# A change to a kernel

A Trainium2 kernel in raw Bass. Each change is traced through the code before it is run; then its result is given, and at the end why.

## The inputs

From the reference program:

~~~python
kernel_name = 'mk_seq_postln_d1_jaxref_r8_c61703'
_drawn_inputs = setup_inputs
def setup_inputs(seed: int=0):
    np.random.seed(seed)
    _w = jnp.asarray
    def _L0_attn_setup():
        import jax, jax.numpy as jnp
        import numpy as np
        D_MODEL = 256
        N_HEADS = 16
        HEAD_DIM = D_MODEL // N_HEADS
        ROPE_THETA = 10000.0
        BATCH = 2
        SEQ_LEN = 256
        def _apply_rope(x):
            S = x.shape[2]
            inv_freq = 1.0 / ROPE_THETA ** (jnp.arange(0, HEAD_DIM, 2, dtype=jnp.float32) / HEAD_DIM)
            t = jnp.arange(S, dtype=jnp.float32)
            freqs = jnp.outer(t, inv_freq)
            cos = jnp.cos(freqs)
            sin = jnp.sin(freqs)
            x1 = x[..., 0::2]
            x2 = x[..., 1::2]
            rot = jnp.stack([x1 * cos - x2 * sin, x1 * sin + x2 * cos], axis=-1)
            return rot.reshape(x.shape)
        key = jax.random.key(seed)
        ks = jax.random.split(key, 5)
        scale = 1.0 / np.sqrt(D_MODEL)
        x = jax.random.normal(ks[0], (BATCH, SEQ_LEN, D_MODEL), dtype=jnp.float32)
        Wq = jax.random.normal(ks[1], (D_MODEL, D_MODEL), dtype=jnp.float32) * scale
        Wk = jax.random.normal(ks[2], (D_MODEL, D_MODEL), dtype=jnp.float32) * scale
        Wv = jax.random.normal(ks[3], (D_MODEL, D_MODEL), dtype=jnp.float32) * scale
        Wo = jax.random.normal(ks[4], (D_MODEL, D_MODEL), dtype=jnp.float32) * scale
        return {'x': x, 'Wq': Wq, 'Wk': Wk, 'Wv': Wv, 'Wo': Wo}
    _L0_attn_in = _L0_attn_setup()
    def _L0_ffn_setup():
        import jax, jax.numpy as jnp
        import numpy as np
        def _sparsify_2to4(h):
            B, S, I = h.shape
            g = h.reshape(B, S, I // 4, 4)
            a = jnp.abs(g)
            _, idx = jax.lax.top_k(a, 2)
            pos = jnp.arange(4)
            mask = (pos == idx[..., 0:1]) | (pos == idx[..., 1:2])
            return (g * mask.astype(g.dtype)).reshape(B, S, I)
        key = jax.random.key(seed)
        k1, k2, k3, k4 = jax.random.split(key, 4)
        B, S, H, I = (4, 256, 256, 1024)
        x = jax.random.normal(k1, (B, S, H), dtype=jnp.float32)
        w_gate = jax.random.normal(k2, (H, I), dtype=jnp.float32) / np.sqrt(H)
        w_up = jax.random.normal(k3, (H, I), dtype=jnp.float32) / np.sqrt(H)
        w_down = jax.random.normal(k4, (I, H), dtype=jnp.float32) / np.sqrt(I)
        return {'x': x, 'w_gate': w_gate, 'w_up': w_up, 'w_down': w_down}
    _L0_ffn_in = _L0_ffn_setup()
    _d = {'L0_attn_x': _L0_attn_in['x'], 'L0_attn_Wq': _L0_attn_in['Wq'], 'L0_attn_Wk': _L0_attn_in['Wk'], 'L0_attn_Wv': _L0_attn_in['Wv'], 'L0_attn_Wo': _L0_attn_in['Wo'], 'L0_ffn_w_gate': _L0_ffn_in['w_gate'], 'L0_ffn_w_up': _L0_ffn_in['w_up'], 'L0_ffn_w_down': _L0_ffn_in['w_down']}
    _x0 = _d['L0_attn_x']
    _d['L0_attn_x'] = jax.random.normal(jax.random.fold_in(jax.random.key(seed), 1), (8, 512, 256), dtype=_x0.dtype)
    del _x0
    return _d
def setup_inputs(seed=0):
    import zlib
    import numpy as np
    out = dict(_drawn_inputs(seed))
    spreads = {}
    factors = {}
    for name, (base, spread) in spreads.items():
        noise = np.random.default_rng([zlib.crc32(name.encode()), seed]).standard_normal(out[name].shape)
        drawn = base * np.exp(spread * noise) if base else spread * noise
        out[name] = jnp.asarray(drawn.astype(out[name].dtype))
    for name, factor in factors.items():
        out[name] = (out[name] * factor).astype(out[name].dtype)
    return out
~~~

## The kernel

This version passes the check below. Parts that the changes do not touch are left out, as marked.

~~~python
from contextlib import ExitStack
import concourse.bass as bass
from concourse import mybir
f32 = mybir.dt.float32
f32r = mybir.dt.float32r
bf16 = mybir.dt.bfloat16
ALU = mybir.AluOpType
ACT = mybir.ActivationFunctionType
AX = mybir.AxisListType
P = 128
B, S, D = 8, 512, 256
H, DH = 16, 16
I = 1024
NT = S // P
NC = D // P
HH = H // 2
EPS = 1e-5
NEG = -1e30
G4 = 4
NG = H // G4
ROWS = 64
ROWS_MAX = 3 * DH
ROWS_EXP = 3 * DH + 2
SLOTS = 20
STEPS = 20
FILLS = 20
Q3, Q02, Q1 = range(3)
FILL_KIND = [(0, Q3), (0, Q02), (1, Q3), (1, Q02), (0, Q1)]
FILL_AT = -25
WTILE = [0, 2, 1, 3]
WIN = 3
FIRST = {Q3: 9, Q02: 2, Q1: 6}
MISC = [
# ... lines 34 to 37 left out
T_PART = [0, 2, 1, 3]
V_FIRST, V_LAST = 0, 3
PV_FIRST_AT, PV_REST_AT = 3, 6
ROPE_AT = [-49, -49, -48, -47, -47, -46, -45, -45, -44, -44, -43, -43]
SPLIT_AT = [-54, -53]
QUARTER_AT = [-32, -30, -25, -20]
ROPE_2_AT = [-4, -4, -4, -2, -2, -1, 0, 1, 2, 3, 4, 5]
QUARTER_2 = [-31, -31, -25, -20]
PROLOGUE = (
# ... lines 47 to 54 left out
LN_AT = [47, 48]
G_FROM, G_TO = -5, SLOTS * (B - 1) + 51
WARM_FROM, WARM, WARM_END = SLOTS * (B - 1), 2, 24
def slot_of(op, b, i):
    if (op, b, i) in PROLOGUE or (b == 0 and op == "T"):
        return None
    at = next(at for o, n, at in MISC if (o, n) == (op, i))
    if b == 2:
        at = AT_2.get((op, i), at)
    return SLOTS * b + at
def batch_at(g, at):
    b, r = divmod(g - at, SLOTS)
    return b if r == 0 and 0 <= b < B else None
def batches_of(g, op, i, later=0):
    return [b for b in range(B) if slot_of(op, b, i) == g - later]
def misc_at(g):
    return [(op, b, i) for op, i, _ in MISC for b in batches_of(g, op, i)]
def bank_uses():
    order = [x for x in PROLOGUE if x[0] != "F"] + [x for g in range(G_FROM, G_TO) for x in misc_at(g)]
    return {x: (n % 3, n // 3 + 1) for n, x in enumerate(order)}
USES = bank_uses()
def wait_apart(engine, spare, semaphore, value):
    engine.wait_ge(semaphore, value)
    if not isinstance(value, int):
        engine.sem_inc(spare, 1)
class Shared:
    def __init__(self, nc, ctx):
        def sb(name, shape, dt=f32):
            return ctx.enter_context(nc.sbuf_tensor(name, shape, dt))
        def stack(pair):
            flat = pair[:].rearrange("p l c k q -> p (l c k q)")
            return flat.rearrange("p (hh n) -> p hh n", n=S)
# ... lines 87 to 91 left out
        self.y_sb = sb("y_sb", [P, NT, D])
        self.x1_out = ctx.enter_context(nc.semaphore("x1_out"))
# ... lines 94 to 96 left out
        self.weights_in = ctx.enter_context(nc.semaphore("ffn_weights_in"))
        self.xr_in = ctx.enter_context(nc.semaphore("xr_in"))
        self.w_parts = ctx.enter_context(nc.semaphore("w_parts"))
    def xr(self):
        return self.xh0[:].rearrange("p c n -> p (c n)").rearrange("p (t d) -> p t d", d=D).bitcast(f32)
    def halves(self):
        return [self.v_sb0[:].rearrange("p t h c -> p t (h c)"), self.qk_rot[:]]
    def raw_weights(self):
        gate, up = [h.rearrange("p (c n) m -> p c (n m)", c=NC) for h in self.halves()]
        down = [t[:].rearrange("p a n -> p (a n)") for t in (self.xT_sb, self.qk_raw)]
        return [gate, up, *down]
def attention_phase(nc, x, xT, wqkvT, woT, cos, sin, ffn_weights, q_parts, k_parts, x1, shared):
    ctx = ExitStack()
    with ctx:
        def sb(name, shape, dt=f32):
            return ctx.enter_context(nc.sbuf_tensor(name, shape, dt))
        def sem(name):
            return ctx.enter_context(nc.semaphore(name))
# ... lines 115 to 123 left out
        mhalf = sb("mhalf", [P, NT])
# ... lines 125 to 149 left out
        y_sb = shared.y_sb
        stats = sb("stats", [P, NT, 6])
        meanvar = sb("meanvar", [P, NT, 2])
        vare = sb("vare", [P, NT])
        rstd = sb("rstd", [P, NT])
        mrstd = sb("mrstd", [P, NT])
        mx_ps = ctx.enter_context(nc.psum_tensor("mx_ps", [P, 2, S], f32))
        ex_ps = ctx.enter_context(nc.psum_tensor("ex_ps", [P, 2, S], f32))
        pv_ps = ctx.enter_context(nc.psum_tensor("pv_ps", [P, S], f32))
        mi_ps = [ctx.enter_context(nc.psum_tensor(f"mi_ps{i}", [P, S], f32)) for i in range(3)]
# ... lines 160 to 162 left out
        const_s = sem("const_s")
# ... lines 164 to 192 left out
        stat = sem("stat")
        mv = sem("mv")
        rs = sem("rs")
        ln = sem("ln")
        x1_out = shared.x1_out
        PER_SPILL, PER_STACK, PER_NM = 4 * 16, 8 * 16, 4 * 16
        PV_PER, MASKS, LN_PER = 2 * NG, 4 * NG, 4
        def bank_of(op, b, i):
            return mi_ps[USES[op, b, i][0]]
        def wait_made(engine, op, b, i):
            bank, use = USES[op, b, i]
            engine.wait_ge(mi_full[bank], use)
        def made(op, b, i):
            return mi_full[USES[op, b, i][0]]
        def wait_evacuated(engine, op, b, i):
            bank, use = USES[op, b, i]
            engine.wait_ge(mi_ev[bank], use)
        def evacuated(op, b, i):
            return mi_ev[USES[op, b, i][0]]
        fourfold = [prob0[:].rearrange("p g n -> p (g n)"), prob13[:].rearrange("p g n -> p (g n)"),
                    oT_sb[0][:].rearrange("p g n -> p (g n)"), v_sb[1][:].rearrange("p t h c -> p (t h c)")]
        def rotated(b):
            return oT_sb[1] if b == 1 else qk_rot
        def fill_banks(b, f):
            return ex_ps if b == 0 and f % 2 else mx_ps
# ... lines 218 to 260 left out
            def load_xT(b):
                sp.wait_ge(x_split, 2 * b)
                sp.dma_start(xT_sb[:], xT[b].rearrange("(c p) n -> p c n", p=P)).then_inc(xT_in, 16)
# ... lines 264 to 295 left out
            def load_x(b):
                if b > 0:
                    sp.wait_ge(x1_out, 16 * b)
                sp.dma_start(y_sb[:], x[b].rearrange("(t p) d -> p t d", p=P)).then_inc(x_in, 16)
            def store_x1(b):
                sp.wait_ge(ln, NT * (b + 1))
                sp.dma_start(x1[b].rearrange("(t p) d -> p t d", p=P), y_sb[:]).then_inc(x1_out, 16)
            def load_ffn_weights():
                sp.wait_ge(pv_done, PV_PER * (B - 1))
                for dst, src in zip(shared.raw_weights(), ffn_weights):
                    sp.dma_start(dst, src).then_inc(shared.weights_in, 16)
                sp.wait_ge(x1_out, 16)
                sp.dma_start(shared.xr(), x1[0].rearrange("(t p) d -> p t d", p=P)).then_inc(shared.xr_in, 16)
# ... lines 309 to 352 left out
            def split_high(b):
                pool.wait_ge(xT_in, 16 * (b + 1))
                if b >= 2:
                    wait_made(pool, "V", b - 2, V_LAST)
                nc.gpsimd.tensor_scalar(xh[b % 2][:], xT_sb[:], 1.0, None, ALU.mult).then_inc(x_split, 1)
            def split_low(b):
                pool.wait_ge(x_split, 2 * b + 1)
                nc.gpsimd.tensor_tensor(xl[b % 2][:], xT_sb[:], xh[b % 2][:].bitcast(f32),
                                        ALU.subtract).then_inc(x_split, 1)
            def keep_causal(block, n):
                nc.gpsimd.affine_select(out=block, in_=block, compare_op=ALU.is_ge, fill=0.0, base=0,
                                        pattern=[[0, n], [1, P]], channel_multiplier=-1).then_inc(masked, 1)
# ... lines 365 to 375 left out
            def layer_norm(b):
                pool.wait_ge(mv, NT * (b + 1))
                if b > 0:
                    pool.wait_ge(ln, NT * b)
                nc.gpsimd.tensor_scalar(vare[:], meanvar[:, :, 1], EPS, None, ALU.add).then_inc(rs, 1)
                pool.wait_ge(rs, LN_PER * b + 1)
                nc.gpsimd.tensor_tensor(rstd[:], vare[:], mhalf[:], ALU.pow).then_inc(rs, 1)
                pool.wait_ge(rs, LN_PER * b + 2)
                nc.gpsimd.tensor_tensor(mrstd[:], meanvar[:, :, 0], rstd[:], ALU.mult).then_inc(rs, 1)
                pool.wait_ge(rs, LN_PER * b + 3)
                nc.gpsimd.tensor_scalar(mrstd[:], mrstd[:], -1.0, None, ALU.mult).then_inc(rs, 1)
# ... lines 387 to 416 left out
            def ev_qk(b, t):
                wait_made(act, "QK", b, t)
                if NT * b + t >= 2:
                    act.wait_ge(rope, 3 * (NT * b + t - 2) + 2)
                nc.scalar.activation(qk_raw[:, t % 2, :], bank_of("QK", b, t)[:], ACT.Copy).then_inc(
                    evacuated("QK", b, t), 1)
# ... lines 423 to 446 left out
            def high_replica(i):
                wait_made(act, "R", 0, i)
                if i >= 4:
                    wait_evacuated(act, "R", 0, i - 4)
                nc.scalar.activation(part_h[:, i % 4, :], bank_of("R", 0, i)[:], ACT.Copy).then_inc(rep_h, 1)
# ... lines 452 to 465 left out
            def ev_nm(b):
                wait_made(act, "nm", b, 0)
                if b > 0:
                    act.wait_ge(nm_dma, PER_NM * b)
                nc.scalar.activation(nmaxT_h[:], bank_of("nm", b, 0)[0:H, :], ACT.Copy).then_inc(nm_h, 1)
            def high_aT(b, c):
                wait_made(act, "aT", b, c)
                if b > 0:
                    wait_made(act, "Wo", b - 1, 1)
                nc.scalar.activation(aT_h[:, c, :], bank_of("aT", b, c)[:], ACT.Copy).then_inc(aT_hs, 1)
# ... lines 476 to 484 left out
            def ev_oT(b, j):
                act.wait_ge(pv_done, PV_PER * b + 2 * j + 2)
                if j == 0 and b > 1:
                    for t in range(NT):
                        wait_made(act, "O", b - 2, t)
                nc.scalar.activation(oT_sb[b % 2][:, j, :], pv_ps[:], ACT.Copy).then_inc(oT_ev, 1)
            def apply_norm(b, u):
                act.wait_ge(rs, LN_PER * (b + 1))
                for t in (2 * u, 2 * u + 1):
                    nc.scalar.activation(y_sb[:, t, :], y_sb[:, t, :], ACT.Identity, bias=mrstd[:, t:t + 1],
                                         scale=rstd[:, t:t + 1]).then_inc(ln, 1)
# ... lines 496 to 606 left out
            def low_aT(b, c):
                dve.wait_ge(aT_hs, NC * b + c + 1)
                nc.vector.tensor_tensor(aT_l[:, c, :], bank_of("aT", b, c)[:], aT_h[:, c, :].bitcast(f32),
                                        ALU.subtract).then_inc(evacuated("aT", b, c), 1)
            def residual(b, u):
                wait_made(dve, "Wo", b, u)
                dve.wait_ge(x_in, 16 * (b + 1))
                y = y_sb[:, 2 * u:2 * u + 2, :]
                nc.vector.tensor_tensor(y, bank_of("Wo", b, u)[:].rearrange("p (t d) -> p t d", t=2), y,
                                        ALU.add).then_inc(evacuated("Wo", b, u), 1)
            def statistics(b, u):
                wait_evacuated(dve, "Wo", b, u)
                if b > 0:
                    dve.wait_ge(mv, NT * b)
                for t in (2 * u, 2 * u + 1):
                    nc.vector.bn_stats(stats[:, t, :], y_sb[:, t, :]).then_inc(stat, 1)
            def mean_and_variance(b):
                for t in range(NT):
                    dve.wait_ge(stat, NT * b + t + 1)
                    if b > 0:
                        dve.wait_ge(rs, LN_PER * b)
                    nc.vector.bn_aggr(meanvar[:, t, :], stats[:, t, :]).then_inc(mv, 1)
# ... lines 629 to 682 left out
            def start_bank(op, b, i):
                bank, use = USES[op, b, i]
                if use > 1:
                    pe.wait_ge(mi_ev[bank], use - 1)
                return mi_ps[bank]
            def three_terms(out, lh, ll, rh, rl):
                terms = [(a, r, c) for c in range(NC) for a, r in ((lh, rh), (lh, rl), (ll, rh))]
                for n, (a, r, c) in enumerate(terms):
                    last = nc.tensor.matmul(out, a(c), r(c), start=n == 0, stop=n == len(terms) - 1)
                return last
# ... lines 693 to 821 left out
            def pv_product(b, j, kt, probs):
                for g in range(G4):
                    last = nc.tensor.matmul(pv_ps[32 * g:32 * g + 32, P * kt:], v_sb[b % 2][:, kt, G4 * j + g, :],
                                            probs(g), start=kt == 0, stop=kt == 2, skip_group_check=True)
                return last
# ... lines 827 to 834 left out
            def pv_rest(b, j):
                pe.wait_ge(masked, MASKS * b + 4 * j + 4)
                pv_product(b, j, 1, lambda g: prob13[:, g, 0:3 * P])
                pv_product(b, j, 3, lambda g: prob13[:, g, 3 * P:])
                pv_product(b, j, 2, lambda g: prob2[:, 2 * (g % 2) + g // 2, :]).then_inc(pv_done, 1)
            def stay_warm(n):
                pe.wait_ge(mx_read, FILLS * B)
                for _ in range(n):
                    nc.tensor.matmul(mx_ps[:, 0, :], wqkv_h[:, 0, 0:P], wqkv_h[:, 0, 0:S], start=True, stop=True)
# ... lines 844 to 883 left out
            stay_warm(WARM_END)
NK = I // P
HALVES = NK // 4
CMP = 10
HIGHS = 2 * HALVES
LN_STEPS = 4
DOWN_AFTER = {5: (0,), 6: (1,), 7: (2, 3)}
XT_AFTER = {1: 0, 5: 1}
def ffn_phase(nc, x1, out, shared):
    ctx = ExitStack()
    with ctx:
        def sb(name, shape, dt=f32):
            return ctx.enter_context(nc.sbuf_tensor(name, shape, dt))
        def sem(name):
            return ctx.enter_context(nc.semaphore(name))
        def ps(name, shape):
            return ctx.enter_context(nc.psum_tensor(name, shape, f32))
        wg_h, wg_l, wu_h, wu_l = [pair[:, part] for pair in (shared.gate, shared.up) for part in range(2)]
        wd_h, wd_l = [sb(n, [P, NK, D], f32r) for n in ("wd_h", "wd_l")]
        ident = shared.ident
        mhalf = sb("mhalf2", [P, NT])
        xr = shared.xr()
        xh = [sb(f"x1h{i}", [P, NC, S], f32r) for i in range(2)]
        xl = [sb(f"x1l{i}", [P, NC, S], f32r) for i in range(2)]
        h = shared.halves()
        g_sb = shared.qk_raw
        y_sb = [shared.xT_sb[:].rearrange("p c (t d) -> p (c t) d", d=D), shared.y_sb[:]]
        mag = sb("mag", [P, 4, S])
        ext = sb("ext", [P, 4, S])
        win = sb("win", [P, 2, 2, S], bf16)
        lim = sb("lim", [P, 4, S], bf16)
        hm_h = [sb(f"hm_h{i}", [P, NK, S], f32r) for i in range(2)]
        hm_l = [sb(f"hm_l{i}", [P, NK, S], f32r) for i in range(2)]
        stats = sb("stats2", [P, NT, 6])
        vare = sb("vare2", [P, NT])
        meanvar = [sb(f"meanvar2_{i}", [P, NT, 2]) for i in range(2)]
        rstd = [sb(f"rstd2_{i}", [P, NT]) for i in range(2)]
        mrstd = [sb(f"mrstd{i}", [P, NT]) for i in range(2)]
        g_ps = [ps(f"g_ps{i}", [P, S]) for i in range(2)]
        u_ps = [ps(f"u_ps{i}", [P, S]) for i in range(2)]
        d_ps = [ps(f"d_ps{i}", [P, S]) for i in range(2)]
        x_ps = ps("x_ps", [P, S])
        w_high = sem("f_w_high")
        w_low = sem("f_w_low")
        const_s = sem("f_const")
        xr_in = shared.xr_in
        y_in = sem("y_in")
        xt_done = sem("xt_done")
# ... lines 932 to 936 left out
        h_s = sem("h_s")
        mag_s = sem("mag_s")
        cmp_s = sem("cmp_s")
        hm_hs = sem("hm_hs")
        hm_ls = [sem(f"hm_ls{a}") for a in range(HALVES)]
        d_done = sem("d_done")
        res = sem("f_res")
        stat = sem("f_stat")
        mv = sem("f_mv")
        rs = sem("f_rs")
        ln = sem("f_ln")
        y_out = sem("y_out")
        spare_pool, spare_dve, spare_sp = sem("f_spare_pool"), sem("f_spare_dve"), sem("f_spare_sp")
        def down_bank(b, t):
            if isinstance(b, int) and b == B - 1:
                return (d_ps[0], d_ps[1], g_ps[0], g_ps[1])[t][:]
            return d_ps[t % 2][:]
        def x_bank(b, c):
            return (d_ps[0] if isinstance(b, int) and b == 0 and c == 1 else x_ps)[:]
        block = ctx.enter_context(nc.Block())
        @block.sync
        def _(sp):
            def load_xr(b):
                sp.wait_ge(xt_done, NC * b)
                sp.dma_start(xr, x1[b].rearrange("(t p) d -> p t d", p=P)).then_inc(xr_in, 16)
            def load_y(b, par):
                sp.dma_start(y_sb[par], x1[b].rearrange("(t p) d -> p t d", p=P)).then_inc(y_in, 16)
            def iteration(b, par, X=True, Dn=True):
                if Dn and not (isinstance(b, int) and b == B - 1):
                    sp.wait_ge(y_in, 16 * (b + 1))
                    load_y(b + 1, 1 - par)
                if X:
                    load_xr(b + 3)
                if Dn:
                    sp.wait_ge(ln, NT * (b + 1))
                    sp.dma_start(out[b].rearrange("(t p) d -> p t d", p=P), y_sb[par]).then_inc(y_out, 16)
                    wait_apart(sp, spare_sp, y_out, 16 * (b + 1))
            load_xr(1)
            sp.wait_ge(shared.x1_out, 16 * B)
            sp.wait_ge(w_low, 2)
            load_y(0, 0)
            iteration(-1, 1, Dn=False)
            with sp.Fori(0, 2) as i:
                iteration(2 * i, 0)
                iteration(2 * i + 1, 1)
            iteration(4, 0)
            for b in range(5, B):
                iteration(b, b % 2, X=False)
        @block.gpsimd
        def _(pool):
            nc.gpsimd.memset(mhalf[:], -0.5).then_inc(const_s, 1)
            pool.wait_ge(const_s, 1)
            def low_hm(b, par):
                pool.wait_ge(hm_hs, HIGHS * b + 2)
                nc.gpsimd.tensor_tensor(hm_l[par][:, 0:4, :], h[0][:], hm_h[par][:, 0:4, :].bitcast(f32),
                                        ALU.subtract).then_inc(hm_ls[0], 1)
            def layer_norm(b, par):
                wait_apart(pool, spare_pool, mv, NT * (b + 1))
                nc.gpsimd.tensor_scalar(vare[:], meanvar[par][:, :, 1], EPS, None, ALU.add).then_inc(rs, 1)
                pool.wait_ge(rs, LN_STEPS * b + 1)
                nc.gpsimd.tensor_tensor(rstd[par][:], vare[:], mhalf[:], ALU.pow).then_inc(rs, 1)
                pool.wait_ge(rs, LN_STEPS * b + 2)
                nc.gpsimd.tensor_tensor(mrstd[par][:], meanvar[par][:, :, 0], rstd[par][:], ALU.mult).then_inc(rs, 1)
                wait_apart(pool, spare_pool, rs, LN_STEPS * b + 3)
                nc.gpsimd.tensor_scalar(mrstd[par][:], mrstd[par][:], -1.0, None, ALU.mult).then_inc(rs, 1)
            low_hm(0, 0)
            with pool.Fori(0, 3) as i:
                low_hm(2 * i + 1, 1)
                layer_norm(2 * i, 0)
                low_hm(2 * i + 2, 0)
                layer_norm(2 * i + 1, 1)
            low_hm(7, 1)
            layer_norm(6, 0)
            layer_norm(7, 1)
        @block.scalar
        def _(act):
            raw = shared.raw_weights()
            def high_down(a):
                nc.scalar.activation(wd_h[:, 4 * a:4 * a + 4, :].rearrange("p k d -> p (k d)"), raw[2 + a],
                                     ACT.Copy).then_inc(w_high, 1)
            def high_x(b, c, par):
                act.wait_ge(xt_done, NC * b + c + 1)
                nc.scalar.activation(xh[par][:, c, :], x_bank(b, c), ACT.Copy).then_inc(xt_h, 1)
            def silu(b, k):
                act.wait_ge(g_done, NK * b + k + 1)
                if not (isinstance(b, int) and b == 0 and k < 2):
                    act.wait_ge(h_s, NK * b + k - 1)
                nc.scalar.activation(g_sb[:, k % 2, :], g_ps[k % 2][:], ACT.Silu).then_inc(silu_s, 1)
            def magnitude(b, a):
                act.wait_ge(h_s, NK * b + 4 * a + 4)
                if not (isinstance(b, int) and b == 0 and a == 0):
                    act.wait_ge(cmp_s, CMP * (HALVES * b + a - 1) + 3)
                nc.scalar.activation(mag[:], h[a][:], ACT.Abs).then_inc(mag_s, 1)
            def high_hm(b, a, par):
                for r in range(2):
                    act.wait_ge(cmp_s, CMP * (HALVES * b + a) + 9 + r)
                    nc.scalar.activation(hm_h[par][:, 4 * a + 2 * r:4 * a + 2 * r + 2, :], h[a][:, 2 * r:2 * r + 2, :],
                                         ACT.Copy).then_inc(hm_hs, 1)
            def apply_norm(b, par):
                act.wait_ge(rs, LN_STEPS * (b + 1))
                for t in range(NT):
                    nc.scalar.activation(y_sb[par][:, t, :], y_sb[par][:, t, :], ACT.Identity, bias=mrstd[par][:, t:t + 1],
                                         scale=rstd[par][:, t:t + 1]).then_inc(ln, 1)
            def iteration(b, par, G=True, X=True, Dn=True, norm=True):
                if G:
                    for k in range(NK):
                        silu(b + 1, k)
                        if norm and k == 2:
                            apply_norm(b - 1, 1 - par)
                        if X and k in XT_AFTER:
                            high_x(b + 2, XT_AFTER[k], par)
                        if k == 3 and Dn:
                            high_hm(b, 1, par)
                        if k == 4:
                            magnitude(b + 1, 0)
                        if k == 7:
                            high_hm(b + 1, 0, 1 - par)
                            magnitude(b + 1, 1)
                else:
                    high_hm(b, 1, par)
                    apply_norm(b - 1, 1 - par)
            for c in range(NC):
                high_x(0, c, 0)
            for a in range(HALVES):
                high_down(a)
            act.wait_ge(w_low, 2)
            iteration(-1, 1, Dn=False, norm=False)
            iteration(0, 0, norm=False)
            with act.Fori(0, 2) as i:
                iteration(2 * i + 1, 1)
                iteration(2 * i + 2, 0)
            iteration(5, 1)
            iteration(6, 0, X=False)
            iteration(7, 1, G=False, X=False)
            apply_norm(7, 1)
        @block.vector
        def _(dve):
            raw = shared.raw_weights()
            def low_down(a):
                dve.wait_ge(w_high, 1 + a)
                nc.vector.tensor_tensor(wd_l[:, 4 * a:4 * a + 4, :].rearrange("p k d -> p (k d)"), raw[2 + a],
                                        wd_h[:, 4 * a:4 * a + 4, :].rearrange("p k d -> p (k d)").bitcast(f32),
                                        ALU.subtract).then_inc(w_low, 1)
            def low_x(b, c, par):
                dve.wait_ge(xt_h, NC * b + c + 1)
                nc.vector.tensor_tensor(xl[par][:, c, :], x_bank(b, c), xh[par][:, c, :].bitcast(f32),
                                        ALU.subtract).then_inc(xt_l, 1)
            def product(b, k):
                dve.wait_ge(silu_s, NK * b + k + 1)
                dve.wait_ge(u_done, NK * b + k + 1)
                if k % 4 == 0 and not (isinstance(b, int) and b == 0):
                    dve.wait_ge(hm_ls[k // 4], (1 + k // 4) * b)
                nc.vector.tensor_tensor(h[k // 4][:, k % 4, :], u_ps[k % 2][:], g_sb[:, k % 2, :],
                                        ALU.mult).then_inc(h_s, 1)
            def compare(b, a, q):
                base = CMP * (HALVES * b + a)
                m = mag[:].rearrange("p (r e) n -> p r e n", r=2)
                if q == 0:
                    dve.wait_ge(mag_s, HALVES * b + a + 1)
                    if not (isinstance(b, int) and b == 0 and a == 0):
                        dve.wait_ge(cmp_s, base)
                    nc.vector.tensor_tensor(ext[:, 1:3, :], m[:, :, 0], m[:, :, 1], ALU.max).then_inc(cmp_s, 1)
                    nc.vector.tensor_tensor(ext[:, 0:4:3, :], m[:, :, 0], m[:, :, 1], ALU.min).then_inc(cmp_s, 1)
                elif q == 1:
                    nc.vector.tensor_tensor(win[:, :, 0], m[:, :, 0], m[:, :, 1], ALU.is_ge).then_inc(cmp_s, 1)
                    dve.wait_ge(cmp_s, base + 3)
                    nc.vector.tensor_scalar(win[:, :, 1], win[:, :, 0], -1.0, 1.0, ALU.mult,
                                            ALU.add).then_inc(cmp_s, 1)
                    nc.vector.tensor_tensor(lim[:, 0:2, :], ext[:, 0:2, :], ext[:, 2:4, :],
                                            ALU.is_ge).then_inc(cmp_s, 1)
                    dve.wait_ge(cmp_s, base + 5)
                    nc.vector.tensor_scalar(lim[:, 2:4, :], lim[:, 0:2, :], -1.0, 1.0, ALU.mult,
                                            ALU.add).then_inc(cmp_s, 1)
                elif q == 2:
                    dve.wait_ge(cmp_s, base + 6)
                    nc.vector.tensor_tensor(win[:], win[:], lim[:, 1:3, None, :].broadcast_to([P, 2, 2, S]),
                                            ALU.min).then_inc(cmp_s, 1)
                    dve.wait_ge(cmp_s, base + 7)
                    nc.vector.tensor_tensor(win[:], win[:], lim[:, 0:4:3, None, :].broadcast_to([P, 2, 2, S]),
                                            ALU.max).then_inc(cmp_s, 1)
                else:
                    dve.wait_ge(cmp_s, base + 8)
                    for r in range(2):
                        nc.vector.tensor_tensor(h[a][:, 2 * r:2 * r + 2, :], h[a][:, 2 * r:2 * r + 2, :],
                                                win[:, r], ALU.mult).then_inc(cmp_s, 1)
            def low_hm(b, par):
                for r in range(2):
                    k = 4 + 2 * r
                    dve.wait_ge(hm_hs, HIGHS * b + 3 + r)
                    nc.vector.tensor_tensor(hm_l[par][:, k:k + 2, :], h[1][:, 2 * r:2 * r + 2, :],
                                            hm_h[par][:, k:k + 2, :].bitcast(f32), ALU.subtract).then_inc(hm_ls[1], 1)
            def residual(b, t, par):
                dve.wait_ge(d_done, NT * b + t + 1)
                if t == 0:
                    dve.wait_ge(y_in, 16 * (b + 1))
                nc.vector.tensor_tensor(y_sb[par][:, t, :], down_bank(b, t)[:, 0:D], y_sb[par][:, t, :], ALU.add).then_inc(res, 1)
            def statistics(b, t, par):
                dve.wait_ge(res, NT * b + t + 1)
                nc.vector.bn_stats(stats[:, t, :], y_sb[par][:, t, :]).then_inc(stat, 1)
            def residual_and_statistics(b, t, par):
                residual(b, t, par)
                if t:
                    statistics(b, t - 1, par)
                if t == NT - 1:
                    statistics(b, t, par)
                    for n in range(NT):
                        wait_apart(dve, spare_dve, stat, NT * b + n + 1)
                        nc.vector.bn_aggr(meanvar[par][:, n, :], stats[:, n, :]).then_inc(mv, 1)
            def iteration(b, par, G=True, X=True, Dn=True):
                if G:
                    for k in range(NK):
                        if k == 4 and Dn:
                            low_hm(b, par)
                        product(b + 1, k)
                        if X and k in XT_AFTER:
                            low_x(b + 2, XT_AFTER[k], par)
                        if k < 3 and Dn:
                            compare(b, 1, k + 1)
                        if k >= 4:
                            compare(b + 1, 0, k - 4)
                        if Dn and k in DOWN_AFTER:
                            for t in DOWN_AFTER[k]:
                                residual_and_statistics(b, t, par)
                    compare(b + 1, 1, 0)
                else:
                    for q in range(1, 4):
                        compare(b, 1, q)
                    low_hm(b, par)
                    for t in range(NT):
                        residual_and_statistics(b, t, par)
            for c in range(NC):
                low_x(0, c, 0)
            for a in range(HALVES):
                low_down(a)
# ... lines 1171 to 1177 left out
        def _(pe):
            def project(b, k, par):
# ... lines 1180 to 1182 left out
                for dst, wh, wl, read, inc in ((g_ps, wg_h, wg_l, silu_s, g_done), (u_ps, wu_h, wu_l, h_s, u_done)):
                    if not first:
                        pe.wait_ge(read, NK * b + k - 1)
                    n = 0
                    for c in range(NC):
# ... lines 1188 to 1190 left out
                            n += 1
                    last.then_inc(inc, 1)
            def down_last(b, par):
                def terms(tiles, pairs, first=False, last=False):
                    for t in range(NT):
                        tok = slice(P * t, P * t + P)
                        todo = [(hm, w, k) for k in tiles for hm, w in pairs]
                        for n, (hm, w, k) in enumerate(todo):
                            product = nc.tensor.matmul(down_bank(b, t)[:, 0:D], hm[par][:, k, tok], w[:, k, :],
                                                       start=first and n == 0, stop=last and n == len(todo) - 1)
                        if last:
                            product.then_inc(d_done, 1)
                high = ((hm_h, wd_h), (hm_h, wd_l))
                low = ((hm_l, wd_h),)
                pe.wait_ge(res, NT * b)
                pe.wait_ge(hm_ls[0], b + 1)
                terms(range(4), high + low, first=True)
                for r in range(2):
                    pe.wait_ge(hm_hs, HIGHS * b + 3 + r)
                    terms(range(4 + 2 * r, 6 + 2 * r), high)
                pe.wait_ge(hm_ls[1], 2 * (b + 1))
                terms(range(4, NK), low, last=True)
            def down(b, t, par):
                if t == 0:
                    for a in range(HALVES):
                        pe.wait_ge(hm_ls[a], (1 + a) * (b + 1))
                if t >= 2:
                    pe.wait_ge(res, NT * b + t - 1)
                tok = slice(P * t, P * t + P)
                n = 0
                for k in range(NK):
                    for hm, w in ((hm_h, wd_h), (hm_h, wd_l), (hm_l, wd_h)):
                        last = nc.tensor.matmul(d_ps[t % 2][:, 0:D], hm[par][:, k, tok], w[:, k, :],
                                                start=n == 0, stop=n == 3 * NK - 1)
                        n += 1
                last.then_inc(d_done, 1)
# ... lines 1227 to 1234 left out
            def iteration(b, par, G=True, X=True, Dn=True):
                if G:
                    for k in range(NK):
                        project(b + 1, k, 1 - par)
                        if X and k in XT_AFTER:
                            transpose_x(b + 2, XT_AFTER[k])
                        if Dn and k in DOWN_AFTER:
                            for t in DOWN_AFTER[k]:
                                down(b, t, par)
                else:
                    down_last(b, par)
# ... lines 1246 to 1254 left out
def build(nc, x, xT, wqkvT, woT, wg, wu, wd, cos, sin, out):
    q_parts = nc.dram_tensor("q_parts", (2, H, 2 * DH, S), f32, kind="Internal").ap()
    k_parts = nc.dram_tensor("k_parts", (2, H, 2 * DH, S), f32, kind="Internal").ap()
    x1 = nc.dram_tensor("x1", (B, S, D), f32, kind="Internal").ap()
# ... lines 1259 to 1265 left out
def kernel(**inputs):
# ... lines 1267 to 1286 left out
    args = [nc.dram_tensor(n, v.shape, mybir.dt.from_np(v.dtype), kind="ExternalInput").ap()
            for n, v in arrays.items()]
    out = nc.dram_tensor("out", (B, S, D), f32, kind="ExternalOutput").ap()
# ... lines 1290 to 1293 left out
~~~

## The check

Each version is built for the chip and then run in the instruction-level simulator with its race detector on. The run must end, and the outputs must be finite and agree with the reference within bounds. A version can fail by a data race, a semaphore race, a deadlock, NaN or inf, wrong values, a read of memory that it has not written, or a refusal by the build. The simulator fills memory that was never written with NaN and refuses most reads of bytes that still belong to an earlier tile.

## Change 1, to the kernel above

~~~diff
--- before.py
+++ after.py
@@ -884,9 +884,10 @@
             stay_warm(WARM_END)
 NK = I // P
 HALVES = NK // 4
-CMP = 10
+CMP = 12
 HIGHS = 2 * HALVES
 LN_STEPS = 4
+LAST_CMP = 11
 DOWN_AFTER = {5: (0,), 6: (1,), 7: (2, 3)}
 XT_AFTER = {1: 0, 5: 1}
 def ffn_phase(nc, x1, out, shared):
@@ -901,21 +902,19 @@
         wg_h, wg_l, wu_h, wu_l = [pair[:, part] for pair in (shared.gate, shared.up) for part in range(2)]
         wd_h, wd_l = [sb(n, [P, NK, D], f32r) for n in ("wd_h", "wd_l")]
         ident = shared.ident
-        mhalf = sb("mhalf2", [P, NT])
         xr = shared.xr()
         xh = [sb(f"x1h{i}", [P, NC, S], f32r) for i in range(2)]
         xl = [sb(f"x1l{i}", [P, NC, S], f32r) for i in range(2)]
         h = shared.halves()
         g_sb = shared.qk_raw
         y_sb = [shared.xT_sb[:].rearrange("p c (t d) -> p (c t) d", d=D), shared.y_sb[:]]
-        mag = sb("mag", [P, 4, S])
-        ext = sb("ext", [P, 4, S])
-        win = sb("win", [P, 2, 2, S], bf16)
-        lim = sb("lim", [P, 4, S], bf16)
+        mhalf = sb("mhalf2", [P, NT])
+        vare = sb("vare2", [P, NT])
+        mag = [sb(f"mag{a}", [P, 4, S]) for a in range(HALVES)]
+        c_x, c_yz, c_st = [sb(n, [P, 4, S], bf16) for n in ("c_x", "c_yz", "c_st")]
         hm_h = [sb(f"hm_h{i}", [P, NK, S], f32r) for i in range(2)]
         hm_l = [sb(f"hm_l{i}", [P, NK, S], f32r) for i in range(2)]
         stats = sb("stats2", [P, NT, 6])
-        vare = sb("vare2", [P, NT])
         meanvar = [sb(f"meanvar2_{i}", [P, NT, 2]) for i in range(2)]
         rstd = [sb(f"rstd2_{i}", [P, NT]) for i in range(2)]
         mrstd = [sb(f"mrstd{i}", [P, NT]) for i in range(2)]
@@ -946,10 +945,11 @@
         rs = sem("f_rs")
         ln = sem("f_ln")
         y_out = sem("y_out")
+        ln_dve = sem("f_ln_dve")
         spare_pool, spare_dve, spare_sp = sem("f_spare_pool"), sem("f_spare_dve"), sem("f_spare_sp")
         def down_bank(b, t):
             if isinstance(b, int) and b == B - 1:
-                return (d_ps[0], d_ps[1], g_ps[0], g_ps[1])[t][:]
+                return (g_ps[0], g_ps[1], u_ps[0], u_ps[1])[t][:]
             return d_ps[t % 2][:]
         def x_bank(b, c):
             return (d_ps[0] if isinstance(b, int) and b == 0 and c == 1 else x_ps)[:]
@@ -968,7 +968,11 @@
                 if X:
                     load_xr(b + 3)
                 if Dn:
-                    sp.wait_ge(ln, NT * (b + 1))
+                    if isinstance(b, int) and b == B - 1:
+                        sp.wait_ge(ln, NT * b + 2)
+                        sp.wait_ge(ln_dve, 2)
+                    else:
+                        sp.wait_ge(ln, NT * (b + 1))
                     sp.dma_start(out[b].rearrange("(t p) d -> p t d", p=P), y_sb[par]).then_inc(y_out, 16)
                     wait_apart(sp, spare_sp, y_out, 16 * (b + 1))
             load_xr(1)
@@ -990,24 +994,24 @@
                 pool.wait_ge(hm_hs, HIGHS * b + 2)
                 nc.gpsimd.tensor_tensor(hm_l[par][:, 0:4, :], h[0][:], hm_h[par][:, 0:4, :].bitcast(f32),
                                         ALU.subtract).then_inc(hm_ls[0], 1)
-            def layer_norm(b, par):
+            def deviation(b, par):
                 wait_apart(pool, spare_pool, mv, NT * (b + 1))
                 nc.gpsimd.tensor_scalar(vare[:], meanvar[par][:, :, 1], EPS, None, ALU.add).then_inc(rs, 1)
-                pool.wait_ge(rs, LN_STEPS * b + 1)
+                wait_apart(pool, spare_pool, rs, LN_STEPS * b + 1)
                 nc.gpsimd.tensor_tensor(rstd[par][:], vare[:], mhalf[:], ALU.pow).then_inc(rs, 1)
-                pool.wait_ge(rs, LN_STEPS * b + 2)
+                wait_apart(pool, spare_pool, rs, LN_STEPS * b + 2)
                 nc.gpsimd.tensor_tensor(mrstd[par][:], meanvar[par][:, :, 0], rstd[par][:], ALU.mult).then_inc(rs, 1)
                 wait_apart(pool, spare_pool, rs, LN_STEPS * b + 3)
                 nc.gpsimd.tensor_scalar(mrstd[par][:], mrstd[par][:], -1.0, None, ALU.mult).then_inc(rs, 1)
             low_hm(0, 0)
             with pool.Fori(0, 3) as i:
                 low_hm(2 * i + 1, 1)
-                layer_norm(2 * i, 0)
+                deviation(2 * i, 0)
                 low_hm(2 * i + 2, 0)
-                layer_norm(2 * i + 1, 1)
+                deviation(2 * i + 1, 1)
             low_hm(7, 1)
-            layer_norm(6, 0)
-            layer_norm(7, 1)
+            deviation(6, 0)
+            deviation(7, 1)
         @block.scalar
         def _(act):
             raw = shared.raw_weights()
@@ -1022,38 +1026,44 @@
                 if not (isinstance(b, int) and b == 0 and k < 2):
                     act.wait_ge(h_s, NK * b + k - 1)
                 nc.scalar.activation(g_sb[:, k % 2, :], g_ps[k % 2][:], ACT.Silu).then_inc(silu_s, 1)
-            def magnitude(b, a):
-                act.wait_ge(h_s, NK * b + 4 * a + 4)
-                if not (isinstance(b, int) and b == 0 and a == 0):
-                    act.wait_ge(cmp_s, CMP * (HALVES * b + a - 1) + 3)
-                nc.scalar.activation(mag[:], h[a][:], ACT.Abs).then_inc(mag_s, 1)
+            def magnitude(b, k):
+                a = k // 4
+                act.wait_ge(h_s, NK * b + k + 1)
+                if k % 4 == 0 and not (isinstance(b, int) and b == 0):
+                    act.wait_ge(cmp_s, CMP * (HALVES * (b - 1) + a) + 3)
+                nc.scalar.activation(mag[a][:, k % 4, :], h[a][:, k % 4, :], ACT.Abs).then_inc(mag_s, 1)
             def high_hm(b, a, par):
                 for r in range(2):
-                    act.wait_ge(cmp_s, CMP * (HALVES * b + a) + 9 + r)
+                    act.wait_ge(cmp_s, CMP * (HALVES * b + a) + 11 + r)
                     nc.scalar.activation(hm_h[par][:, 4 * a + 2 * r:4 * a + 2 * r + 2, :], h[a][:, 2 * r:2 * r + 2, :],
                                          ACT.Copy).then_inc(hm_hs, 1)
-            def apply_norm(b, par):
+            def last_high_hm(b, par):
+                for u in range(2):
+                    tok = slice(D * u, D * u + D)
+                    act.wait_ge(cmp_s, CMP * (HALVES * b + 1) + LAST_CMP * (u + 1))
+                    nc.scalar.activation(hm_h[par][:, 4:NK, tok], h[1][:, :, tok], ACT.Copy).then_inc(hm_hs, 1)
+            def apply_norm(b, par, tiles=range(NT)):
                 act.wait_ge(rs, LN_STEPS * (b + 1))
-                for t in range(NT):
+                for t in tiles:
                     nc.scalar.activation(y_sb[par][:, t, :], y_sb[par][:, t, :], ACT.Identity, bias=mrstd[par][:, t:t + 1],
                                          scale=rstd[par][:, t:t + 1]).then_inc(ln, 1)
             def iteration(b, par, G=True, X=True, Dn=True, norm=True):
                 if G:
                     for k in range(NK):
                         silu(b + 1, k)
+                        if k > 0:
+                            magnitude(b + 1, k - 1)
                         if norm and k == 2:
                             apply_norm(b - 1, 1 - par)
                         if X and k in XT_AFTER:
                             high_x(b + 2, XT_AFTER[k], par)
                         if k == 3 and Dn:
                             high_hm(b, 1, par)
-                        if k == 4:
-                            magnitude(b + 1, 0)
                         if k == 7:
+                            magnitude(b + 1, 7)
                             high_hm(b + 1, 0, 1 - par)
-                            magnitude(b + 1, 1)
                 else:
-                    high_hm(b, 1, par)
+                    last_high_hm(b, par)
                     apply_norm(b - 1, 1 - par)
             for c in range(NC):
                 high_x(0, c, 0)
@@ -1068,7 +1078,7 @@
             iteration(5, 1)
             iteration(6, 0, X=False)
             iteration(7, 1, G=False, X=False)
-            apply_norm(7, 1)
+            apply_norm(7, 1, range(0, NT, 2))
         @block.vector
         def _(dve):
             raw = shared.raw_weights()
@@ -1088,37 +1098,58 @@
                     dve.wait_ge(hm_ls[k // 4], (1 + k // 4) * b)
                 nc.vector.tensor_tensor(h[k // 4][:, k % 4, :], u_ps[k % 2][:], g_sb[:, k % 2, :],
                                         ALU.mult).then_inc(h_s, 1)
+            def compare_firsts(a, tok):
+                m = mag[a][:, :, tok]
+                nc.vector.tensor_tensor(c_x[:, 0:4:2, tok], m[:, 0:4:2], m[:, 1:4:2], ALU.is_ge).then_inc(cmp_s, 1)
+                nc.vector.tensor_tensor(c_yz[:, 0:2, tok], m[:, 0:2], m[:, 2:4], ALU.is_ge).then_inc(cmp_s, 1)
+            def compare_rest(a, tok, base):
+                m = mag[a][:, :, tok]
+                nc.vector.tensor_tensor(c_yz[:, 2:4, tok], m[:, 0:2], m[:, 3:1:-1], ALU.is_ge).then_inc(cmp_s, 1)
+                dve.wait_ge(cmp_s, base + 1)
+                nc.vector.tensor_scalar(c_x[:, 1, tok], c_x[:, 0, tok], 1.0, None, ALU.add).then_inc(cmp_s, 1)
+                nc.vector.tensor_scalar(c_x[:, 3, tok], c_x[:, 2, tok], -1.0, 1.0, ALU.mult, ALU.add).then_inc(cmp_s, 1)
+                dve.wait_ge(cmp_s, base + 4)
+                nc.vector.tensor_scalar(c_x[:, 0, tok], c_x[:, 0, tok], -1.0, 2.0, ALU.mult, ALU.add).then_inc(cmp_s, 1)
+            def count_and_keep(tok, base):
+                dve.wait_ge(cmp_s, base + 3)
+                nc.vector.tensor_tensor(c_st[:, 0:2, tok], c_yz[:, 0:2, tok], c_yz[:, 2:4, tok], ALU.add).then_inc(cmp_s, 1)
+                nc.vector.tensor_tensor(c_st[:, 2:4, tok], c_yz[:, 0:2, tok], c_yz[:, 3:1:-1, tok], ALU.add).then_inc(cmp_s, 1)
+                dve.wait_ge(cmp_s, base + 8)
+                nc.vector.tensor_tensor(c_yz[:, 0:2, tok], c_st[:, 0:2, tok], c_x[:, 0:2, tok], ALU.is_ge).then_inc(cmp_s, 1)
+                nc.vector.tensor_tensor(c_yz[:, 2:4, tok], c_x[:, 2:4, tok], c_st[:, 2:4, tok], ALU.is_ge).then_inc(cmp_s, 1)
             def compare(b, a, q):
                 base = CMP * (HALVES * b + a)
-                m = mag[:].rearrange("p (r e) n -> p r e n", r=2)
+                tok = slice(0, S)
                 if q == 0:
-                    dve.wait_ge(mag_s, HALVES * b + a + 1)
+                    dve.wait_ge(mag_s, NK * b + 4 * a + 4)
                     if not (isinstance(b, int) and b == 0 and a == 0):
                         dve.wait_ge(cmp_s, base)
-                    nc.vector.tensor_tensor(ext[:, 1:3, :], m[:, :, 0], m[:, :, 1], ALU.max).then_inc(cmp_s, 1)
-                    nc.vector.tensor_tensor(ext[:, 0:4:3, :], m[:, :, 0], m[:, :, 1], ALU.min).then_inc(cmp_s, 1)
+                    compare_firsts(a, tok)
                 elif q == 1:
-                    nc.vector.tensor_tensor(win[:, :, 0], m[:, :, 0], m[:, :, 1], ALU.is_ge).then_inc(cmp_s, 1)
-                    dve.wait_ge(cmp_s, base + 3)
-                    nc.vector.tensor_scalar(win[:, :, 1], win[:, :, 0], -1.0, 1.0, ALU.mult,
-                                            ALU.add).then_inc(cmp_s, 1)
-                    nc.vector.tensor_tensor(lim[:, 0:2, :], ext[:, 0:2, :], ext[:, 2:4, :],
-                                            ALU.is_ge).then_inc(cmp_s, 1)
-                    dve.wait_ge(cmp_s, base + 5)
-                    nc.vector.tensor_scalar(lim[:, 2:4, :], lim[:, 0:2, :], -1.0, 1.0, ALU.mult,
-                                            ALU.add).then_inc(cmp_s, 1)
+                    compare_rest(a, tok, base)
                 elif q == 2:
-                    dve.wait_ge(cmp_s, base + 6)
-                    nc.vector.tensor_tensor(win[:], win[:], lim[:, 1:3, None, :].broadcast_to([P, 2, 2, S]),
-                                            ALU.min).then_inc(cmp_s, 1)
-                    dve.wait_ge(cmp_s, base + 7)
-                    nc.vector.tensor_tensor(win[:], win[:], lim[:, 0:4:3, None, :].broadcast_to([P, 2, 2, S]),
-                                            ALU.max).then_inc(cmp_s, 1)
+                    count_and_keep(tok, base)
                 else:
-                    dve.wait_ge(cmp_s, base + 8)
+                    dve.wait_ge(cmp_s, base + 10)
                     for r in range(2):
                         nc.vector.tensor_tensor(h[a][:, 2 * r:2 * r + 2, :], h[a][:, 2 * r:2 * r + 2, :],
-                                                win[:, r], ALU.mult).then_inc(cmp_s, 1)
+                                                c_yz[:, 2 * r:2 * r + 2, :], ALU.mult).then_inc(cmp_s, 1)
+            def last_compare(b, u):
+                base = CMP * (HALVES * b + 1) + LAST_CMP * u
+                tok = slice(D * u, D * u + D)
+                if u == 0:
+                    dve.wait_ge(mag_s, NK * (b + 1))
+                dve.wait_ge(cmp_s, base)
+                compare_firsts(1, tok)
+                compare_rest(1, tok, base)
+                count_and_keep(tok, base)
+                dve.wait_ge(cmp_s, base + 10)
+                nc.vector.tensor_tensor(h[1][:, :, tok], h[1][:, :, tok], c_yz[:, :, tok], ALU.mult).then_inc(cmp_s, 1)
+            def last_low_hm(b, par, u):
+                tok = slice(D * u, D * u + D)
+                dve.wait_ge(hm_hs, HIGHS * b + 3 + u)
+                nc.vector.tensor_tensor(hm_l[par][:, 4:NK, tok], h[1][:, :, tok],
+                                        hm_h[par][:, 4:NK, tok].bitcast(f32), ALU.subtract).then_inc(hm_ls[1], 1)
             def low_hm(b, par):
                 for r in range(2):
                     k = 4 + 2 * r
@@ -1133,15 +1164,21 @@
             def statistics(b, t, par):
                 dve.wait_ge(res, NT * b + t + 1)
                 nc.vector.bn_stats(stats[:, t, :], y_sb[par][:, t, :]).then_inc(stat, 1)
+            def mean_and_variance(b, par):
+                for n in range(NT):
+                    wait_apart(dve, spare_dve, stat, NT * b + n + 1)
+                    nc.vector.bn_aggr(meanvar[par][:, n, :], stats[:, n, :]).then_inc(mv, 1)
             def residual_and_statistics(b, t, par):
                 residual(b, t, par)
                 if t:
                     statistics(b, t - 1, par)
                 if t == NT - 1:
                     statistics(b, t, par)
-                    for n in range(NT):
-                        wait_apart(dve, spare_dve, stat, NT * b + n + 1)
-                        nc.vector.bn_aggr(meanvar[par][:, n, :], stats[:, n, :]).then_inc(mv, 1)
+                    mean_and_variance(b, par)
+            def last_apply_norm(b, par, t):
+                dve.wait_ge(rs, LN_STEPS * b + 2)
+                nc.vector.tensor_scalar(y_sb[par][:, t, :], y_sb[par][:, t, :], meanvar[par][:, t, 0:1],
+                                        rstd[par][:, t:t + 1], ALU.subtract, ALU.mult).then_inc(ln_dve, 1)
             def iteration(b, par, G=True, X=True, Dn=True):
                 if G:
                     for k in range(NK):
@@ -1157,13 +1194,17 @@
                         if Dn and k in DOWN_AFTER:
                             for t in DOWN_AFTER[k]:
                                 residual_and_statistics(b, t, par)
-                    compare(b + 1, 1, 0)
+                    if not (isinstance(b, int) and b + 1 == B - 1):
+                        compare(b + 1, 1, 0)
                 else:
-                    for q in range(1, 4):
-                        compare(b, 1, q)
-                    low_hm(b, par)
+                    last_compare(b, 0)
+                    last_compare(b, 1)
+                    for u in range(2):
+                        last_low_hm(b, par, u)
                     for t in range(NT):
                         residual_and_statistics(b, t, par)
+                    for t in range(1, NT, 2):
+                        last_apply_norm(b, par, t)
             for c in range(NC):
                 low_x(0, c, 0)
             for a in range(HALVES):
@@ -1191,10 +1232,10 @@
                             n += 1
                     last.then_inc(inc, 1)
             def down_last(b, par):
-                def terms(tiles, pairs, first=False, last=False):
-                    for t in range(NT):
+                def terms(tiles, ks, pairs, first=False, last=False):
+                    for t in tiles:
                         tok = slice(P * t, P * t + P)
-                        todo = [(hm, w, k) for k in tiles for hm, w in pairs]
+                        todo = [(hm, w, k) for k in ks for hm, w in pairs]
                         for n, (hm, w, k) in enumerate(todo):
                             product = nc.tensor.matmul(down_bank(b, t)[:, 0:D], hm[par][:, k, tok], w[:, k, :],
                                                        start=first and n == 0, stop=last and n == len(todo) - 1)
@@ -1202,14 +1243,17 @@
                             product.then_inc(d_done, 1)
                 high = ((hm_h, wd_h), (hm_h, wd_l))
                 low = ((hm_l, wd_h),)
-                pe.wait_ge(res, NT * b)
+                pe.wait_ge(h_s, NK * (b + 1))
+                pe.wait_ge(hm_hs, HIGHS * b + 2)
+                terms(range(NT), range(4), high, first=True)
                 pe.wait_ge(hm_ls[0], b + 1)
-                terms(range(4), high + low, first=True)
-                for r in range(2):
-                    pe.wait_ge(hm_hs, HIGHS * b + 3 + r)
-                    terms(range(4 + 2 * r, 6 + 2 * r), high)
-                pe.wait_ge(hm_ls[1], 2 * (b + 1))
-                terms(range(4, NK), low, last=True)
+                terms(range(NT), range(4), low)
+                for u in range(2):
+                    tiles = (2 * u, 2 * u + 1)
+                    pe.wait_ge(hm_hs, HIGHS * b + 3 + u)
+                    terms(tiles, range(4, NK), high)
+                    pe.wait_ge(hm_ls[1], 2 * b + 1 + u)
+                    terms(tiles, range(4, NK), low, last=True)
             def down(b, t, par):
                 if t == 0:
                     for a in range(HALVES):
~~~

### Trace

1. Hunks in order.
 - `CMP` 10→12, new `LAST_CMP = 11`.
 - Tensors: `mhalf`, `vare` move; `mag` becomes two buffers; `ext`, `win`, `lim` become bf16 `c_x`, `c_yz`, `c_st`.
 - Semaphore `ln_dve` added; last `down_bank` is `(g_ps[0], g_ps[1], u_ps[0], u_ps[1])`.
 - SP's last store waits on `ln` and `ln_dve`.
 - Pool: `layer_norm` renamed `deviation`, with two waits through `wait_apart`.
 - ACT: `magnitude` per k, `last_high_hm`, `apply_norm` with a tile list.
 - DVE: new comparison steps, `last_compare`, `last_low_hm`, `mean_and_variance`, `last_apply_norm`.
 - PE: `down_last` reordered, with `tiles` and `ks`.

2. Counts of `cmp_s`. `compare_firsts` gives 2, `compare_rest` 4 (numbers 3 to 6), `count_and_keep` 4 (7 to 10), q=3 gives 2 (11, 12). The sum is 12 = `CMP`. `high_hm` waits for `+ 11 + r`, which are the two multiplies. `last_compare` gives 2+4+4+1 = 11 = `LAST_CMP`. For b=7, a=1 the base is 12·15 = 180; u=0 ends at 191 and u=1 at 202. `last_high_hm` waits for 191 and 202. The constants agree.

3. Is the selection still the top two of four? x0 = m0≥m1 and x2 = m2≥m3 go to `c_x` rows 0 and 2. `c_yz` holds y0 = m0≥m2, y1 = m1≥m3, and from `m[:, 3:1:-1]` (rows 3, 2) z0 = m0≥m3, z1 = m1≥m2. Row 0 is kept when y0+z0 ≥ 2−x0. Row 1 is kept when y1+z1 ≥ 1+x0. Row 2 wins at least two exactly when x2 ≥ y0+z1, and row 3 when 1−x2 ≥ y1+z0. `c_st[2:4]` is `(y0,y1) + (z1,z0)`, as needed. Ties go to the lower index as in `top_k`, and 0, 1, 2 are exact in bf16.

4. Hazards on the scratch, base 0. Increment 3 writes `c_yz[2:4]`. `wait base+1` precedes the read of `c_x[0]`; increment 5 reads row 2 from the same first write. `wait base+4` orders the in-place rewrite of `c_x[:, 0]` behind its reader, increment 4. `wait base+3` covers all of `c_yz` before the sums. `wait base+8` covers `c_x` (last written at 6), both `c_st` writes and the sums' reads of `c_yz`, which is then overwritten. `wait base+10` precedes the multiply. The next comparison starts with `wait base`, after the last reader of `c_yz`. ACT and DVE are strict FIFO queues by the Trainium skill's TensorE page, and each count here has one incrementing engine. Nothing is left unordered.

5. Can `mag[a]` be overwritten too early? `magnitude(b, k)` at k%4==0 waits for `CMP * (HALVES * (b - 1) + a) + 3`. For b=1, a=0 that is 3, and for a=1 it is 15. The third operation is the last reader of `m`. The first batch skips the wait on buffers new to this phase. For k%4≠0 the earlier wait on the same queue holds. DVE's read waits for `mag_s` 8b+4a+4: four increments for a=0, eight for a=1.

6. Does the finer magnitude hang ACT? Middle trip b=3, producing batch 4. At k=4 ACT runs silu(4), needing products 0..2, then magnitude 3, needing product 3. DVE after product 3 meets `low_hm(3)`, which needs `high_hm(3,1)`, issued by ACT at k=3 after magnitude 2. That one needs `compare(3,1,3)`, which DVE ran at k=2. DVE then runs product 4 and `compare(4,0,0)`, which needs magnitude 3. At k=7, magnitude 7 needs product 7, and `high_hm(4,0)` needs `compare(4,0,3)`, which follows product 7 on DVE. `compare(4,1,0)` needs magnitude 7, placed before `high_hm`. At k=5, magnitude 4 needs `compare(3,1,1)`, done at k=0. No cycle forms. First trip: iteration −1 has no Dn and the same order holds.

7. Do h overwrites stay ordered? `product(b,0)` and `product(b,4)` keep their `hm_ls` waits; those totals follow `high_hm`, comparison and `mag_s`, so ACT's reads of the old h have ended. The multiply in `last_compare` follows `mag_s` 64, hence `h_s` 64.

8. Last batch on DVE: iteration 6 skips `compare(7,1,0)`, and `last_compare(7,0)` waits for 180, which is the end of `compare(7,0,3)`. For u=1, base 191, columns 256..511. `last_low_hm` waits for `hm_hs` 28+3+u = 31, 32, which `last_high_hm` raises. `hm_ls[1]` stands at 14 and goes to 15, 16; PE waits for `2*b+1+u` = 15, 16. Tiles 2u, 2u+1 cover tokens 256u to 256u+255, the same halves.

9. Banks of `down_last`: are g and u free? `h_s` 64 means all products have read `u_ps`, and each product waited for its silu, which read `g_ps`. So the dropped `res` wait guarded `d_ps`, which the last batch no longer writes. Each tile owns one bank, `start` is set once per tile at the first high term, and `stop` on the last low term. The interleaving crosses banks only, so no `first_mm` clears another group's bits (the Trainium skill's PSUM page). `d_done` comes in order t=0..3: 29 to 32. DVE reads `g_ps[0]` while PE works elsewhere, since PE never returns to a finished tile.

10. PE operands: `hm_hs` 30 gives the high rows 0..3, `hm_ls[0]` 8 gives their low rows, then 31/32 and 15/16. The overwrite of `hm_h[1]` follows batch 6's projections, issued after `down(5)`. Every term (hh, hl, lh over 8 k) occurs once.

11. Final norm. `rs` 28+2 = 30 says `rstd[1]` is written, and Pool had waited for `mv` 32, so `meanvar[1]` is complete too. DVE computes (y−mean)·rstd on tiles 1, 3; ACT does tiles 0, 2 after `rs` 32. The two `[P,1]` scalars are both fp32. ACT's `ln` reaches 28+2 = 30 and `ln_dve` 2; SP waits for exactly both. The tiles are disjoint, and Pool writes only `mrstd` after 30, which DVE does not read.

12. Pool: `deviation` writes `vare` after the previous batch's wait for step 3, past its reader `pow`. `wait_apart` adds only a spare increment nobody waits on.

13. Space: mag and scratch grow from 24,576 to 28,672 bytes per partition. Phase tensors printed sum to about 127,000, and the shared ones recoverable from views to about 66,000, against roughly 212,992. The complete total needs the left-out shared lines, yet the margin is wide. Moving `mhalf` changes which attention bytes it reuses; its memset precedes its use through `const_s`. The block boundary's synchronisation is not printed, and other phase tensors reuse those bytes likewise.

14. Legality: the reversed slices give step −512 elements on an inner dimension, partition dimension untouched. The skill's VectorE page mentions negative unit steps but does not state how the builder slices; an access pattern carries a signed start and step. Both inputs cover 128 partitions from the same quadrant.

15. Weighing: no failing place was found. The riskiest new access is PE's write into `g_ps`/`u_ps` in `down_last`, closed by `pe.wait_ge(h_s, NK * (b + 1))`; next is the in-place `c_x[:, 0]`, closed by `base + 4`. Remaining doubt lies with the builder on reversed slices. The forecast is a pass.

Verdict before the run: it passes the check (chance of passing: 88 in 100).

### Result

The version passed the check. It also gave the right result on a Trainium2 chip.

## Why change 1 passed

A near version failed with a semaphore race:

~~~text
SemaphoreRace: DVE (I-8196) increments semaphore 173:f_ln from 28 to 29 and is not ordered after SP (I-7113)'s wait for it >= 28, which can be met by Activation (I-7606) (incremented it to 25), Activation (I-7607) (incremented it to 26), Activation (I-7608) (incremented it to 27), Activation (I-7609) (incremented it to 28) and also by Activation (I-7606) (incremented it to 25), Activation (I-7607) (incremented it to 26), Activation (I-7608) (incremented it to 27) and this update: on hardware the wait may pass after either.
~~~

From that version to this one (the hunks that bear on the fault; 5 others are left out):

~~~diff
--- before.py
+++ after.py
@@ -943,5 +946,6 @@
         ln = sem("f_ln")
         y_out = sem("y_out")
-        spare_dve, spare_sp = sem("f_spare_dve"), sem("f_spare_sp")
+        ln_dve = sem("f_ln_dve")
+        spare_pool, spare_dve, spare_sp = sem("f_spare_pool"), sem("f_spare_dve"), sem("f_spare_sp")
         def down_bank(b, t):
             if isinstance(b, int) and b == B - 1:
@@ -965,5 +969,9 @@
                     load_xr(b + 3)
                 if Dn:
-                    sp.wait_ge(ln, NT * (b + 1))
+                    if isinstance(b, int) and b == B - 1:
+                        sp.wait_ge(ln, NT * b + 2)
+                        sp.wait_ge(ln_dve, 2)
+                    else:
+                        sp.wait_ge(ln, NT * (b + 1))
                     sp.dma_start(out[b].rearrange("(t p) d -> p t d", p=P), y_sb[par]).then_inc(y_out, 16)
                     wait_apart(sp, spare_sp, y_out, 16 * (b + 1))
@@ -1157,9 +1175,9 @@
                 if t == NT - 1:
                     statistics(b, t, par)
-                    mean_and_deviation(b, par)
+                    mean_and_variance(b, par)
             def last_apply_norm(b, par, t):
-                dve.wait_ge(rs, LN_STEPS * (b + 1))
-                nc.vector.tensor_scalar(y_sb[par][:, t, :], y_sb[par][:, t, :], rstd[par][:, t:t + 1],
-                                        mrstd[par][:, t:t + 1], ALU.mult, ALU.add).then_inc(ln, 1)
+                dve.wait_ge(rs, LN_STEPS * b + 2)
+                nc.vector.tensor_scalar(y_sb[par][:, t, :], y_sb[par][:, t, :], meanvar[par][:, t, 0:1],
+                                        rstd[par][:, t:t + 1], ALU.subtract, ALU.mult).then_inc(ln_dve, 1)
             def iteration(b, par, G=True, X=True, Dn=True):
                 if G:
~~~

The change splits the last batch's normalisation over two engines: ACT takes tiles 0 and 2, DVE takes 1 and 3 through `last_apply_norm`. The fragile place is the completion count. SP's store of batch 6 waits for `ln` at `NT * (b + 1)` = 28, and 25 to 28 come from ACT's `apply_norm` of batch 6. DVE's part waits only for `rs` of batch 7, which says nothing about ACT having finished batch 6.

This version gives DVE its own counter, `.then_inc(ln_dve, 1)`. Every increment of `ln` is then ACT's, in queue order: 28 means batch 6 is normalised, and 29 and 30 come after. SP's last store waits for `ln` at `NT * b + 2` = 30 and for `ln_dve` at 2, which covers all four tiles.

The near version ended the same DVE instruction with `.then_inc(ln, 1)`. Its message names this: SP's wait for 28 can be met by four ACT increments, or by three and DVE's. The last store there waited for 32 of the mixed count. The store of batch 6 could then start with one tile not yet normalised; that outcome was not run.

The deciding rule, that no two different sets of unordered increments may each meet one wait, comes from the message.

The trace in hindsight. Step 11 decided it: it counts `ln` to 30 and `ln_dve` to 2 and finds that SP waits for both. It does not look at SP's earlier wait for 28, the one the near version broke, and step 15 ranks other accesses as riskiest.

Step 10 is false in "follows batch 6's projections, issued after `down(5)`". Batch 6 is projected in iteration 5, interleaved with `down(5, t)`. The projections that protect `hm_h[1]` are batch 7's, in iteration 6. The conclusion stands.

Step 13 rested partly on left-out shared lines and an unprinted block boundary, and step 14 on an assumption about the builder. The result settles that the space fits and that the reversed slices build and give right values.

To carry over. When part of a step moves to a second engine, check every wait on its completion semaphore, earlier batches' waits included: the new engine's increment must be ordered after each wait that does not count it, or after the increments which that wait counted, or be counted on a semaphore of its own.
